# A change to a kernel

A Trainium2 kernel in raw Bass. Each change is traced through the code before it is run; then its result is given, and at the end why.

## The inputs

From the reference program:

~~~python
kernel_name = 'mk_macaron_d2_jaxref_r8_8a33c1'
~~~

The reference program's inputs, by name, type and shape:

~~~text
L0_attn_x: float32 [4, 512, 128]
L0_attn_in_proj_w: float32 [512, 128]
L0_attn_conv_w: float32 [256, 1, 4]
L0_attn_conv_b: float32 [256]
L0_attn_x_proj_w: float32 [33, 256]
L0_attn_dt_proj_w: float32 [256, 1]
L0_attn_dt_proj_b: float32 [256]
L0_attn_A_log: float32 [256, 16]
L0_attn_D: float32 [256]
L0_attn_out_proj_w: float32 [128, 256]
L0_ffn_w1_w: float32 [512, 128]
L0_ffn_w1_s: float32 [512]
L0_ffn_w2_w: float32 [512, 128]
L0_ffn_w2_s: float32 [512]
L0_ffn_h1_w: float32 [512, 512]
L0_ffn_h1_s: float32 [512]
L0_ffn_h2_w: float32 [512, 512]
L0_ffn_h2_s: float32 [512]
L0_ffn_w3_w: float32 [128, 512]
L0_ffn_w3_s: float32 [128]
L1_attn_Wq: float32 [128, 1024]
L1_attn_bq: float32 [1024]
L1_attn_Wkv: float32 [128, 256]
L1_attn_bkv: float32 [256]
L1_attn_Wo: float32 [1024, 128]
L1_ffn_gate_w: float32 [64, 128]
L1_ffn_gate_bias: float32 [64]
L1_ffn_Wg: float32 [64, 88, 128]
L1_ffn_Wu: float32 [64, 88, 128]
L1_ffn_Wd: float32 [64, 128, 88]
L1_ffn_Sg: float32 [176, 128]
L1_ffn_Su: float32 [176, 128]
L1_ffn_Sd: float32 [128, 176]
~~~

## The kernel

This version passes the check below. Parts that the changes do not touch are left out, as marked.

~~~python
from contextlib import ExitStack
import numpy as np
import concourse.bass as bass
from concourse import mybir
P = 128
T = 512
NB = 4
NT = T * NB
HID = 512
HC = HID // P
DS = 16
MC = 2
HEADS = 8
E, I = 64, 88
NG = 8
CH = E * I // P
PAIRS = CH // 2
NTT = NT // P
EPS = 1e-5
NEG = -1e30
GONE = -3e38
F32 = mybir.dt.float32
F32R = mybir.dt.float32r
ACT = mybir.ActivationFunctionType
ALU = mybir.AluOpType
AX = mybir.AxisListType.X
C_W1, C_W2, C_H1, C_H2, C_W3 = 0, 4, 8, 12, 16
C_CONV, C_CB, C_DTW, C_DTB, C_D = 17, 25, 27, 29, 31
C_ALOG, C_BQ, C_BK, C_EPS = 33, 65, 73, 74
NCOL = 75
R_GB, R_BV, NROW = 0, 64, 192
K_ID, K_MASK, K_PE, K_TIE, K_ID64, K_ID32, NCONST = 0, 128, 256, 768, 832, 896, 928
W_G, W_U, W_H1, W_H2, W_3, NW = 0, 512, 1024, 3072, 5120, 5632
M_IN, M_X, M_OUT, NM = 0, 512, 578, 834
A_Q, A_K, A_V, A_O, NA = 0, 1024, 1152, 1280, 2304
S_R, S_G, S_U, NS = 0, 64, 240, 416
def program(nc, d):
    ctx = ExitStack()
    with ctx:
        def keeper(stack):
            return lambda name, shape, dt=F32: stack.enter_context(nc.sbuf_tensor(name, shape, dt))
        def sem(name):
            return ctx.enter_context(nc.semaphore(name))
        sb = keeper(ctx)
        x = sb("x", [P, NT])
        xn_hi = sb("xn_hi", [P, NT], F32R)
        xn_lo = sb("xn_lo", [P, NT], F32R)
        ln_c = sb("ln_c", [P, NT])
        ln_t = sb("ln_t", [P, NT])
        cols = sb("cols", [P, NCOL])
# ... lines 51 to 87 left out
        with ExitStack() as layer:
# ... lines 89 to 111 left out
            with ExitStack() as s:
# ... lines 113 to 119 left out
                p32 = fb("p32", [P, 4, T])
                pt_hi, pt_lo = fb("pt_hi", [P, 3, T], F32R), fb("pt_lo", [P, 3, T], F32R)
                o_hi, o_lo = fb("o_hi", [P, 2, T], F32R), fb("o_lo", [P, 2, T], F32R)
                st = fb("st", [P, 2, 4, 4])
                maskr, idr = fb("maskr", [P, P], F32R), fb("idr", [P, P], F32R)
        ps = ctx.enter_context(nc.psum_tensor("ps", [P, 8, T], F32))
        ident = const[:, K_ID:K_ID + P]
# ... lines 127 to 136 left out
            def __init__(self, sems, base):
                self.sems, self.base = sems, base
            def __getitem__(self, name):
                return self.sems[name]
            def __call__(self, name, n):
                return self.sems[name], self.base[name] + n
        def group(tag, counts, runs):
            sems = {n: sem(f"{tag}_{n}") for n in counts}
            primed.extend(sems.values())
            return [Signals(sems, {n: 1 + k * c for n, c in counts.items()}) for k in range(runs)]
        primed, primed_all = [], sem("primed_all")
        TILES = 2 * NB + CH * NB
        ROUTE_STEPS = 26
        LN = group("ln", dict.fromkeys("mean centred squared var dev inv diag spread normed xn_hi xn_lo".split(), NB), 6)
# ... lines 151 to 156 left out
        M, = group("mix", dict.fromkeys((
            "raw_in w_hi w_lo dt_w sel_set inproj zproj biased conv xc sz xc_hi xc_lo bcdt "
            "bc_hi bc_lo v nabs e ln dt du b_spread c_spread da db h c_copy hc y_sum ylin "
            "gated g_hi g_lo out x_new aexp bc_zero dt_b").split(), 0), 1)
        A, = group("att", dict.fromkeys((
            "mask xb_hi xb_lo kv k32 k_hi k_lo v32 v_hi v_lo qp q32 q_hi q_lo s "
            "mx nmx p inv pn pt pt_hi pt_lo o o_hi o_lo y x_new").split(), 0), 1)
        block = ctx.enter_context(nc.Block())
        def end_phase(eng):
            eng.drain().then_inc(phase_end, 1)
        def start_phase(eng, k):
            eng.wait_ge(phase_end, 4 * k)
        def cut(b):
            return slice(b * T, (b + 1) * T)
        def mm3(pe, out, w_hi, w_lo, x_hi, x_lo, start, stop):
            pe.matmul(out, w_hi, x_hi, start=start, stop=False, skip_group_check=True)
            pe.matmul(out, w_hi, x_lo, start=False, stop=False, skip_group_check=True)
            return pe.matmul(out, w_lo, x_hi, start=False, stop=stop, skip_group_check=True)
        def split_hi(act, hi, full):
            return act.activation(hi, full, ACT.Identity)
        def split_lo(eng, lo, full, hi):
            return eng.tensor_tensor(lo, full, hi.bitcast(F32), ALU.subtract)
        def ln_pe(pe, L):
            def mean(b):
                pe.matmul(ps[:, b, :], mean_w[:, :], x[:, cut(b)], start=True, stop=True).then_inc(L["mean"], 1)
            def var(b):
                pe.wait_ge(*L("squared", b + 1))
                for t in range(4):
                    tt = slice(b * T + t * P, b * T + (t + 1) * P)
                    last = pe.matmul(ps[:, 4 + b, t:t + 1], ln_t[:, tt], mean_w[:, 0:1], start=True, stop=True, skip_group_check=True)
                last.then_inc(L["var"], 1)
            def spread(b):
                pe.wait_ge(*L("diag", b + 1))
                pe.matmul(ps[:, 4 + b, :], mean_w[:, :], ln_t[:, cut(b)], start=True, stop=True).then_inc(L["spread"], 1)
            mean(0)
            mean(1)
# ... lines 193 to 202 left out
        def banks_free(pe, L):
            pe.wait_ge(*L("centred", NB))
            pe.wait_ge(*L("normed", NB))
        def ln_dve(dve, L):
            def centre(b):
                dve.wait_ge(*L("mean", b + 1))
                dve.tensor_tensor(ln_c[:, cut(b)], x[:, cut(b)], ps[:, b, :], ALU.subtract).then_inc(L["centred"], 1)
            def diagonal(b):
                r = rstd[:, 4 * b:4 * b + 4]
                dve.wait_ge(*L("dev", b + 1))
                dve.reciprocal(r, r).then_inc(L["inv"], 1)
                dve.wait_ge(*L("inv", b + 1))
                dve.scalar_tensor_tensor(ln_t[:, cut(b)].rearrange("p (t n) -> p t n", t=4), ident.unsqueeze(1).broadcast_to([P, 4, P]),
                                         float(P), r.unsqueeze(2).broadcast_to([P, 4, P]), ALU.mult, ALU.mult).then_inc(L["diag"], 1)
            def normalise(b):
                dve.wait_ge(*L("spread", b + 1))
                dve.tensor_tensor(ln_c[:, cut(b)], ln_c[:, cut(b)], ps[:, 4 + b, :], ALU.mult).then_inc(L["normed"], 1)
            centre(0)
            centre(1)
# ... lines 222 to 231 left out
        def ln_act(act, L):
            def square(b):
                act.wait_ge(*L("centred", b + 1))
                act.activation(ln_t[:, cut(b)], ln_c[:, cut(b)], ACT.Square).then_inc(L["squared"], 1)
            def deviation(b):
                act.wait_ge(*L("var", b + 1))
                act.activation(rstd[:, 4 * b:4 * b + 4], ps[:, 4 + b, 0:4], ACT.Sqrt, bias=cols[:, C_EPS:C_EPS + 1]).then_inc(L["dev"], 1)
            def high(b):
                act.wait_ge(*L("normed", b + 1))
                split_hi(act, xn_hi[:, cut(b)], ln_c[:, cut(b)]).then_inc(L["xn_hi"], 1)
            square(0)
            square(1)
# ... lines 244 to 299 left out
            def split(i, layer_, o):
                q = 4 * layer_ + o
                dve.tensor_copy(hid_hi[:, layer_, o, :], f_h[:, o, :]).then_inc(S["hid_hi"], 1)
                dve.wait_ge(*S("hid_hi", 12 * i + q + 1))
                split_lo(dve, hid_lo[:, layer_, o, :], f_h[:, o, :], hid_hi[:, layer_, o, :]).then_inc(S["hid_lo"], 1)
# ... lines 305 to 318 left out
                dve.scalar_tensor_tensor(x[:, blk], ps[:, 3, :], w3_half[:, :], x[:, blk], ALU.mult, ALU.add).then_inc(S["x_new"], 1)
# ... lines 320 to 479 left out
                dve.tensor_tensor(x[:, blk], x[:, blk], ps[:, 6, :], ALU.add).then_inc(M["x_new"], 1)
# ... lines 481 to 488 left out
        SHARED = 2 * NB
        PER = 2 * NB
# ... lines 491 to 644 left out
        def moe_dve(dve, S):
# ... lines 646 to 650 left out
            NGT = NTT * NG
# ... lines 652 to 655 left out
            def out_of(tile, lo, n):
                return tile[:, lo:lo + NGT * n].rearrange("p (g k) -> p g k", k=n)
# ... lines 658 to 711 left out
            def gate(t, buf, rows_):
                dve.wait_ge(*S("up", t + 1))
                dve.wait_ge(*S("silu", t + 1))
                if not (isinstance(t, int) and t < 2):
                    dve.wait_ge(*S("weighted", t - 1))
                dve.tensor_tensor(e_p[0:rows_, buf % 2, :], e_s[0:rows_, buf, :], ps[0:rows_, 5, :], ALU.mult).then_inc(S["gated"], 1)
                dve.wait_ge(*S("gated", t + 1))
                if not (isinstance(t, int) and t < 4):
# ... lines 720 to 723 left out
            with dve.Fori(0, PAIRS) as i:
                for j in range(PER):
                    t = PER * i + SHARED + j
                    gate(t, j % 4, P)
                    dve.wait_ge(*S("spread", PER * i + j + 1))
                    dve.tensor_tensor(e_h[:, j % 4, :], e_p[:, j % 2, :], ps[:, 6, :], ALU.mult).then_inc(S["weighted"], 1)
            for b in range(NB):
                dve.wait_ge(*S("down", SHARED + PER * (PAIRS - 1) + NB + b + 1))
                dve.scalar_tensor_tensor(x[:, cut(b)], ps[:, b, :], 0.5, x[:, cut(b)], ALU.mult, ALU.add).then_inc(S["x_new"], 1)
        def moe_load_small(sp, S):
            sp.dma_start(s_raw[:, :], d["l1_small"]).then_inc(S["small_in"], 16)
            sp.dma_start(sd_raw[:, :, :], d["sd"]).then_inc(S["small_in"], 16)
# ... lines 736 to 747 left out
        SCALE = float(P) ** -0.5
        S_AT = {0: (1, 384), 1: (2, 0), 2: (1, 0), 3: (0, 0)}
        PT_AT = {0: (3, 0), 1: (4, 0), 2: (2, 256), 3: (4, 384)}
        def scores_at(r):
            bank, lo = S_AT[r]
            return ps[:, bank, lo:lo + P * (r + 1)]
        S_BANKS = ((3,), (2, 0), (1,))
        PT_UNITS = ((3, 0, T), (4, 0, T), (2, 256, 256))
        PT_PART = {0: (0, 0), 1: (1, 0), 2: (2, 0), 3: (1, 384)}
        def pt_psum(unit):
            bank, lo, n = PT_UNITS[unit]
            return ps[:, bank, lo:lo + n]
        def pt_at(kb):
            bank, lo = PT_AT[kb]
            return ps[:, bank, lo:lo + T - P * kb]
        def att_pe(pe, L):
            def q_proj(i, h):
                pe.wait_ge(*A("q32", 8 * i + h))
                w = slice(A_Q + h * P, A_Q + (h + 1) * P)
                mm3(pe, ps[:, 5, :], ah[:, w], al[:, w], xb_hi[:, :], xb_lo[:, :], True, True).then_inc(A["qp"], 1)
            def score(i, h):
                pe.wait_ge(*A("q_lo", 8 * i + h + 1))
                pe.wait_ge(*A("p", 4 * (8 * i + h)))
                for bank, tiles in enumerate(S_BANKS):
                    if bank == 2:
                        pe.wait_ge(*A("pt_lo", 3 * (8 * i + h)))
                    for r in tiles:
                        n = P * (r + 1)
                        q = slice(r * P, n)
                        out = scores_at(r)
                        pe.matmul(out, q_hi[:, h % 2, q], k_hi[:, 0:n], start=True, stop=False, skip_group_check=True)
                        pe.matmul(out, q_hi[:, h % 2, q], k_lo[:, 0:n], start=False, stop=False, skip_group_check=True)
                        pe.matmul(out, q_lo[:, h % 2, q], k_hi[:, 0:n], start=False, stop=False, skip_group_check=True)
                        last = pe.matmul(out[:, r * P:n], idr[:, :], maskr[:, :], start=False, stop=True, skip_group_check=True)
                    last.then_inc(A["s"], 1)
            def turn(i, h):
                pe.wait_ge(*A("pn", 4 * (8 * i + h) + 4))
                pe.wait_ge(*A("pt_lo", 3 * (8 * i + h)))
                for tiles in ((0,), (1, 3), (2,)):
                    for kb in tiles:
                        for r in range(kb, 4):
                            last = pe.transpose(pt_at(kb)[:, (r - kb) * P:(r - kb + 1) * P], p32[:, r, kb * P:(kb + 1) * P], ident)
                    last.then_inc(A["pt"], 1)
            def values(i, h):
                pe.wait_ge(*A("o_lo", 8 * i + h))
                for kb in range(4):
                    unit, lo = PT_PART[kb]
                    if kb < 3:
                        pe.wait_ge(*A("pt_lo", 3 * (8 * i + h) + kb + 1))
                    n = T - kb * P
                    last = mm3(pe, ps[:, 6, kb * P:T], v_hi[:, kb, :], v_lo[:, kb, :], pt_hi[:, unit, lo:lo + n],
                               pt_lo[:, unit, lo:lo + n], kb == 0, kb == 3)
                last.then_inc(A["o"], 1)
            def out_proj(i, h):
                pe.wait_ge(*A("o_lo", 8 * i + h + 1))
                if h == 0:
                    pe.wait_ge(*A("x_new", i))
                w = slice(A_O + h * P, A_O + (h + 1) * P)
                mm3(pe, ps[:, 7, :], ah[:, w], al[:, w], o_hi[:, h % 2, :], o_lo[:, h % 2, :], h == 0, h == HEADS - 1)\
                    .then_inc(A["y"], 1)
            pe.wait_ge(*A("mask", 2))
            pe.wait_ge(a_lo, 1)
            banks_free(pe, L)
            with pe.Fori(0, NB) as i:
                pe.wait_ge(*A("xb_lo", i + 1))
                pe.wait_ge(*A("q32", 8 * i))
                pe.wait_ge(*A("o_lo", 8 * i))
                w = slice(A_K, A_K + P)
                mm3(pe, ps[:, 5, :], ah[:, w], al[:, w], xb_hi[:, :], xb_lo[:, :], True, True).then_inc(A["kv"], 1)
                w = slice(A_V, A_V + P)
                for t in range(4):
                    tt = slice(t * P, (t + 1) * P)
                    out = ps[:, 6, tt]
                    pe.matmul(out, xb_hi[:, tt], ah[:, w], start=True, stop=False, skip_group_check=True)
                    pe.matmul(out, xb_hi[:, tt], al[:, w], start=False, stop=False, skip_group_check=True)
                    last = pe.matmul(out, xb_lo[:, tt], ah[:, w], start=False, stop=True, skip_group_check=True)
                last.then_inc(A["kv"], 1)
                pe.wait_ge(*A("k32", i + 1))
                q_proj(i, 0)
                pe.wait_ge(*A("k_lo", i + 1))
                pe.wait_ge(*A("v_lo", i + 1))
                score(i, 0)
                for h in range(HEADS):
                    if h + 1 < HEADS:
                        q_proj(i, h + 1)
                    turn(i, h)
                    if h + 1 < HEADS:
                        score(i, h + 1)
                    if h:
                        out_proj(i, h - 1)
                    values(i, h)
                out_proj(i, HEADS - 1)
        def att_act(act):
            with act.Fori(0, NB) as i:
                def q_high(h):
                    act.wait_ge(*A("q32", 8 * i + h + 1))
                    act.wait_ge(*A("s", 3 * (8 * i + (h - 1 if h >= 2 else 0))))
                    split_hi(act, q_hi[:, h % 2, :], q32[:, h % 2, :]).then_inc(A["q_hi"], 1)
                def probs(h):
                    act.wait_ge(*A("nmx", 8 * i + h + 1))
                    act.wait_ge(*A("pt", 3 * (8 * i + h)))
                    for r in (3, 2, 0, 1):
                        act.activation(p32[:, r, 0:P * (r + 1)], scores_at(r), ACT.Exp, scale=SCALE, bias=st[:, h % 2, 1, r:r + 1],
                                       accum_out=st[:, h % 2, 2, r:r + 1]).then_inc(A["p"], 1)
                def o_high(h):
                    act.wait_ge(*A("o", 8 * i + h + 1))
                    act.wait_ge(*A("y", 8 * i + (h - 1 if h >= 2 else 0)))
                    act.activation(o_hi[:, h % 2, :], ps[:, 6, :], ACT.Identity).then_inc(A["o_hi"], 1)
                act.wait_ge(*A("k32", i + 1))
                split_hi(act, k_hi[:, :], kv32[:, 0, :]).then_inc(A["k_hi"], 1)
                act.wait_ge(*A("v32", i + 1))
                act.activation(v_hi[:, :, :].rearrange("p t n -> p (t n)"), kv32[:, 1, :], ACT.Identity).then_inc(A["v_hi"], 1)
                q_high(0)
                probs(0)
                for h in range(HEADS):
                    if h:
                        o_high(h - 1)
                    if h + 1 < HEADS:
                        q_high(h + 1)
                    for unit, (_, _, n) in enumerate(PT_UNITS):
                        act.wait_ge(*A("pt", 3 * (8 * i + h) + unit + 1))
                        act.wait_ge(*A("o", 8 * i + h))
                        act.activation(pt_hi[:, unit, 0:n], pt_psum(unit), ACT.Identity).then_inc(A["pt_hi"], 1)
                    if h + 1 < HEADS:
                        probs(h + 1)
                o_high(HEADS - 1)
        def att_dve(dve, L):
            dve.tensor_copy(idr[:, :], ident).then_inc(A["mask"], 1)
            dve.tensor_copy(maskr[:, :], const[:, K_MASK:K_MASK + P]).then_inc(A["mask"], 1)
            pe_t = const[:, K_PE:K_PE + T]
            with dve.Fori(0, NB) as i:
                blk = bass.ds(i * T, T)
                def q_full(h):
                    dve.wait_ge(*A("qp", 8 * i + h + 1))
                    dve.wait_ge(*A("q_lo", 8 * i + (h - 1 if h >= 2 else 0)))
                    dve.scalar_tensor_tensor(q32[:, h % 2, :], ps[:, 5, :], cols[:, C_BQ + h:C_BQ + h + 1], pe_t,
                                             ALU.add, ALU.add).then_inc(A["q32"], 1)
                def maxima(h):
                    for r in (3, 2, 0, 1):
                        dve.wait_ge(*A("s", 3 * (8 * i + h) + {3: 1, 2: 2, 0: 2, 1: 3}[r]))
                        dve.tensor_reduce(st[:, h % 2, 0, r:r + 1], scores_at(r), AX, ALU.max).then_inc(A["mx"], 1)
                    dve.wait_ge(*A("mx", 4 * (8 * i + h) + 4))
                    dve.tensor_scalar(st[:, h % 2, 1, :], st[:, h % 2, 0, :], -SCALE, None, ALU.mult).then_inc(A["nmx"], 1)
                def o_low(h):
                    dve.wait_ge(*A("o_hi", 8 * i + h + 1))
                    split_lo(dve, o_lo[:, h % 2, :], ps[:, 6, :], o_hi[:, h % 2, :]).then_inc(A["o_lo"], 1)
                dve.wait_ge(*L("xn_lo", NB))
                dve.wait_ge(*A("qp", 8 * i))
                dve.tensor_copy(xb_hi[:, :], xn_hi[:, blk].bitcast(F32)).then_inc(A["xb_hi"], 1)
                dve.wait_ge(*A("xb_hi", i + 1))
                dve.tensor_copy(xb_lo[:, :], xn_lo[:, blk].bitcast(F32)).then_inc(A["xb_lo"], 1)
                dve.wait_ge(*A("kv", 2 * i + 1))
                dve.scalar_tensor_tensor(kv32[:, 0, :], ps[:, 5, :], cols[:, C_BK:C_BK + 1], pe_t, ALU.add, ALU.add).then_inc(A["k32"], 1)
                dve.wait_ge(*A("kv", 2 * i + 2))
                dve.tensor_tensor(kv32[:, 1, :].rearrange("p (t n) -> p t n", t=4), ps[:, 6, :].rearrange("p (t n) -> p t n", t=4),
                                  rows[:, R_BV:R_BV + P].unsqueeze(1).broadcast_to([P, 4, P]), ALU.add).then_inc(A["v32"], 1)
                q_full(0)
                maxima(0)
                for h in range(HEADS):
                    if h:
                        o_low(h - 1)
                    if h + 1 < HEADS:
                        q_full(h + 1)
                    dve.wait_ge(*A("p", 4 * (8 * i + h) + 4))
                    dve.reciprocal(st[:, h % 2, 3, :], st[:, h % 2, 2, :]).then_inc(A["inv"], 1)
                    dve.wait_ge(*A("inv", 8 * i + h + 1))
                    for r in range(4):
                        n = P * (r + 1)
                        dve.tensor_scalar(p32[:, r, 0:n], p32[:, r, 0:n], st[:, h % 2, 3, r:r + 1], None, ALU.mult).then_inc(A["pn"], 1)
                    for unit, (_, _, n) in enumerate(PT_UNITS):
                        dve.wait_ge(*A("pt_hi", 3 * (8 * i + h) + unit + 1))
                        split_lo(dve, pt_lo[:, unit, 0:n], pt_psum(unit), pt_hi[:, unit, 0:n]).then_inc(A["pt_lo"], 1)
                    if h + 1 < HEADS:
                        maxima(h + 1)
                o_low(HEADS - 1)
                dve.wait_ge(*A("y", 8 * i + 8))
                dve.tensor_tensor(x[:, blk], x[:, blk], ps[:, 7, :], ALU.add).then_inc(A["x_new"], 1)
        def att_pool(pool):
            with pool.Fori(0, NB) as i:
                pool.wait_ge(*A("k_hi", i + 1))
                split_lo(pool, k_lo[:, :], kv32[:, 0, :], k_hi[:, :]).then_inc(A["k_lo"], 1)
                pool.wait_ge(*A("v_hi", i + 1))
                split_lo(pool, v_lo[:, :, :].rearrange("p t n -> p (t n)"), kv32[:, 1, :],
                         v_hi[:, :, :].rearrange("p t n -> p (t n)")).then_inc(A["v_lo"], 1)
                for h in range(HEADS):
                    pool.wait_ge(*A("q_hi", 8 * i + h + 1))
                    split_lo(pool, q_lo[:, h % 2, :], q32[:, h % 2, :], q_hi[:, h % 2, :]).then_inc(A["q_lo"], 1)
        FFN_CUTS = (W_G, W_H1, W_H2, NW)
        @block.sync
        def _(sp):
            sp.dma_start(x[:, 0:T], d["x"][:, 0:T]).then_inc(loaded, 16)
            sp.dma_start(x[:, T:NT], d["x"][:, T:NT]).then_inc(loaded, 16)
            sp.dma_start(cols[:, :], d["cols"]).then_inc(loaded, 16)
            for k in range(3):
                w = slice(FFN_CUTS[k], FFN_CUTS[k + 1])
                sp.dma_start(w_raw[:, w], d["ffn"][:, w]).then_inc(ffn_in[k], 16)
            sp.dma_start(const[:, :], d["const"]).then_inc(loaded, 16)
            sp.dma_start(rows[:, :], d["rows"]).then_inc(loaded, 16)
            sp.wait_ge(primed_all, 1)
            start_phase(sp, 1)
            sp.dma_start(m_raw[:, 0:NM], d["mixer"]).then_inc(M["raw_in"], 16)
            start_phase(sp, 3)
            moe_load_small(sp, E1)
            sp.dma_start(a_raw[:, :], d["attn"]).then_inc(a_in, 16)
            moe_load(sp, E1)
            start_phase(sp, 5)
            moe_load_small(sp, E2)
            moe_load(sp, E2)
            start_phase(sp, 6)
            sp.dma_start(d["out"], x[:, :]).then_inc(stored, 16)
            sp.wait_ge(stored, 16)
        @block.tensor
        def _(pe):
            pe.wait_ge(primed_all, 1)
            pe.wait_ge(ones_set, 1)
            pe.wait_ge(loaded, 80)
            ln_pe(pe, LN[0])
            pe.wait_ge(w_split, 4)
            ffn_pe(pe, F1, LN[0])
            end_phase(pe)
            start_phase(pe, 1)
            ln_pe(pe, LN[1])
            mix_pe(pe, LN[1])
            end_phase(pe)
            start_phase(pe, 2)
            ln_pe(pe, LN[2])
            ffn_pe(pe, F2, LN[2])
            end_phase(pe)
            start_phase(pe, 3)
            ln_pe(pe, LN[3])
            moe_pe(pe, E1, LN[3])
            end_phase(pe)
            start_phase(pe, 4)
            ln_pe(pe, LN[4])
            att_pe(pe, LN[4])
            end_phase(pe)
            start_phase(pe, 5)
            ln_pe(pe, LN[5])
            moe_pe(pe, E2, LN[5])
            end_phase(pe)
        @block.scalar
        def _(act):
            act.wait_ge(primed_all, 1)
            act.wait_ge(loaded, 80)
            act.wait_ge(ones_set, 3)
            ln_act(act, LN[0])
            act.wait_ge(ffn_in[2], 16)
            split_hi(act, wh[:, W_H2:NW], w_raw[:, W_H2:NW]).then_inc(w_hi_c, 1)
            ffn_act(act, F1)
            end_phase(act)
            start_phase(act, 1)
            act.wait_ge(*M("raw_in", 16))
            split_hi(act, mh[:, :], m_raw[:, 0:NM]).then_inc(M["w_hi"], 1)
            ln_act(act, LN[1])
            mix_act(act)
            end_phase(act)
            start_phase(act, 2)
            ln_act(act, LN[2])
            ffn_act(act, F2)
            end_phase(act)
            start_phase(act, 3)
            moe_act(act, E1)
            ln_act(act, LN[3])
            act.wait_ge(a_in, 16)
            split_hi(act, ah[:, :], a_raw[:, :]).then_inc(a_hi, 1)
            moe_act_tiles(act, E1)
            end_phase(act)
            start_phase(act, 4)
            ln_act(act, LN[4])
            att_act(act)
            end_phase(act)
            start_phase(act, 5)
            moe_act(act, E2)
            ln_act(act, LN[5])
            moe_act_tiles(act, E2)
            end_phase(act)
        @block.vector
        def _(dve):
            dve.wait_ge(primed_all, 1)
            dve.memset(mean_w[:, :], 1.0 / P).then_inc(ones_set, 1)
            dve.wait_ge(loaded, 80)
            dve.tensor_scalar(w3_half[:, :], cols[:, C_W3:C_W3 + 1], 0.5, None, ALU.mult).then_inc(ones_set, 1)
            dve.memset(cols[:, C_EPS:C_EPS + 1], EPS).then_inc(ones_set, 1)
            dve.wait_ge(ones_set, 3)
            for k in range(2):
                w = slice(FFN_CUTS[k], FFN_CUTS[k + 1])
                dve.wait_ge(ffn_in[k], 16)
                dve.tensor_copy(wh[:, w], w_raw[:, w]).then_inc(w_split, 1)
                dve.wait_ge(w_split, 2 * k + 1)
                split_lo(dve, wl[:, w], w_raw[:, w], wh[:, w]).then_inc(w_split, 1)
            ln_dve(dve, LN[0])
            ffn_dve(dve, F1)
            end_phase(dve)
            start_phase(dve, 1)
            ln_dve(dve, LN[1])
            mix_dve(dve)
            end_phase(dve)
            start_phase(dve, 2)
            ln_dve(dve, LN[2])
            ffn_dve(dve, F2)
            end_phase(dve)
            start_phase(dve, 3)
            ln_dve(dve, LN[3])
            moe_dve(dve, E1)
            end_phase(dve)
            start_phase(dve, 4)
            ln_dve(dve, LN[4])
            att_dve(dve, LN[4])
            end_phase(dve)
            start_phase(dve, 5)
            ln_dve(dve, LN[5])
            moe_dve(dve, E2)
            end_phase(dve)
        @block.gpsimd
        def _(pool):
            for signal in primed:
                pool.sem_inc(signal, 1)
            pool.sem_inc(primed_all, 1)
            ln_pool(pool, LN[0])
            pool.wait_ge(w_hi_c, 1)
            split_lo(pool, wl[:, W_H2:NW], w_raw[:, W_H2:NW], wh[:, W_H2:NW]).then_inc(w_split_c, 1)
            end_phase(pool)
            start_phase(pool, 1)
            pool.memset(bc[4 * DS:P, :].bitcast(F32), 0.0).then_inc(M["bc_zero"], 1)
            pool.wait_ge(*M("bc_zero", 1))
            pool.wait_ge(*M("w_hi", 1))
            split_lo(pool, ml[:, :], m_raw[:, 0:NM], mh[:, :]).then_inc(M["w_lo"], 1)
            ln_pool(pool, LN[1])
            mix_pool(pool)
            end_phase(pool)
            start_phase(pool, 2)
            ln_pool(pool, LN[2])
            end_phase(pool)
            start_phase(pool, 3)
            moe_pool(pool, E1)
            ln_pool(pool, LN[3])
            pool.wait_ge(a_hi, 1)
            split_lo(pool, al[:, :], a_raw[:, :], ah[:, :]).then_inc(a_lo, 1)
            moe_pool_tiles(pool, E1)
            end_phase(pool)
            start_phase(pool, 4)
            ln_pool(pool, LN[4])
            att_pool(pool)
            end_phase(pool)
            start_phase(pool, 5)
            moe_pool(pool, E2)
            ln_pool(pool, LN[5])
            moe_pool_tiles(pool, E2)
            end_phase(pool)
def constants():
    k = np.zeros((P, NCONST), np.float32)
    p = np.arange(P)
    k[:, K_ID:K_ID + P] = np.eye(P)
    k[:, K_MASK:K_MASK + P] = np.where(p[None, :] > p[:, None], NEG, 0.0)
    inv_freq = np.exp(np.float32(-np.log(10000.0)) * np.arange(0, P, 2, dtype=np.float32) / np.float32(P))
    ang = np.arange(T, dtype=np.float32)[:, None] * inv_freq.astype(np.float32)[None, :]
    k[0::2, K_PE:K_PE + T] = np.sin(ang).T
# ... lines 1105 to 1111 left out
def kernel(**a):
# ... lines 1113 to 1116 left out
    def chunks(w):
        return w.reshape(-1, P, w.shape[-1]).transpose(1, 0, 2).reshape(P, -1)
    def column(v):
        return v.reshape(-1, P).T
# ... lines 1121 to 1142 left out
    d = {k[3:]: nc.dram_tensor(k, v.shape, F32, kind="ExternalInput").ap() for k, v in arrays.items()}
    d["out"] = nc.dram_tensor("out", (P, NT), F32, kind="ExternalOutput").ap()
# ... lines 1145 to 1148 left out
~~~

## The check

Each version is built for the chip and then run in the instruction-level simulator with its race detector on. The run must end, and the outputs must be finite and agree with the reference within bounds. A version can fail by a data race, a semaphore race, a deadlock, NaN or inf, wrong values, a read of memory that it has not written, or a refusal by the build. The simulator fills memory that was never written with NaN and refuses most reads of bytes that still belong to an earlier tile.

## Change 1, to the kernel above

~~~diff
--- before.py
+++ after.py
@@ -17,7 +17,7 @@
 PAIRS = CH // 2
 NTT = NT // P
 EPS = 1e-5
-NEG = -1e30
+MASKED = 1e30
 GONE = -3e38
 F32 = mybir.dt.float32
 F32R = mybir.dt.float32r
@@ -120,7 +120,9 @@
                 p32 = fb("p32", [P, 4, T])
                 pt_hi, pt_lo = fb("pt_hi", [P, 3, T], F32R), fb("pt_lo", [P, 3, T], F32R)
                 o_hi, o_lo = fb("o_hi", [P, 2, T], F32R), fb("o_lo", [P, 2, T], F32R)
-                st = fb("st", [P, 2, 4, 4])
+                o32 = fb("o32", [P, T])
+                k_add = fb("k_add", [P, T])
+                st = fb("st", [P, 2, 3, 4])
                 maskr, idr = fb("maskr", [P, P], F32R), fb("idr", [P, P], F32R)
         ps = ctx.enter_context(nc.psum_tensor("ps", [P, 8, T], F32))
         ident = const[:, K_ID:K_ID + P]
@@ -159,8 +161,8 @@
             "bc_hi bc_lo v nabs e ln dt du b_spread c_spread da db h c_copy hc y_sum ylin "
             "gated g_hi g_lo out x_new aexp bc_zero dt_b").split(), 0), 1)
         A, = group("att", dict.fromkeys((
-            "mask xb_hi xb_lo kv k32 k_hi k_lo v32 v_hi v_lo qp q32 q_hi q_lo s "
-            "mx nmx p inv pn pt pt_hi pt_lo o o_hi o_lo y x_new").split(), 0), 1)
+            "mask k_add xb_hi xb_lo kp vp k32 k_hi k_lo v32 v_hi v_lo qp q32 q_hi q_lo s "
+            "min p inv pn pt pt_hi pt_lo o o32 o_hi o_lo y x_new").split(), 0), 1)
         block = ctx.enter_context(nc.Block())
         def end_phase(eng):
             eng.drain().then_inc(phase_end, 1)
@@ -748,55 +750,85 @@
         SCALE = float(P) ** -0.5
         S_AT = {0: (1, 384), 1: (2, 0), 2: (1, 0), 3: (0, 0)}
         PT_AT = {0: (3, 0), 1: (4, 0), 2: (2, 256), 3: (4, 384)}
+        ORDER = (3, 2, 0, 1)
         def scores_at(r):
             bank, lo = S_AT[r]
             return ps[:, bank, lo:lo + P * (r + 1)]
-        S_BANKS = ((3,), (2, 0), (1,))
-        PT_UNITS = ((3, 0, T), (4, 0, T), (2, 256, 256))
+        PT_UNITS = (((2,), 2, 256, 2), ((1, 3), 1, T, 4), ((0,), 0, T, 4))
         PT_PART = {0: (0, 0), 1: (1, 0), 2: (2, 0), 3: (1, 384)}
-        def pt_psum(unit):
-            bank, lo, n = PT_UNITS[unit]
-            return ps[:, bank, lo:lo + n]
         def pt_at(kb):
             bank, lo = PT_AT[kb]
             return ps[:, bank, lo:lo + T - P * kb]
+        def pt_psum(unit):
+            (kb, *_), _, n, _ = PT_UNITS[unit]
+            bank, lo = PT_AT[kb]
+            return ps[:, bank, lo:lo + n]
         def att_pe(pe, L):
-            def q_proj(i, h):
-                pe.wait_ge(*A("q32", 8 * i + h))
+            def k_proj(i, blk, first=False):
+                if not first:
+                    pe.wait_ge(*A("q32", 8 * i - 2))
+                w = slice(A_K, A_K + P)
+                mm3(pe, ps[:, 5, :], ah[:, w], al[:, w], xn_hi[:, blk], xn_lo[:, blk], True, True).then_inc(A["kp"], 1)
+            def v_proj(i, x_hi, x_lo, first=False):
+                if not first:
+                    pe.wait_ge(*A("xb_lo", i))
+                    pe.wait_ge(*A("p", 32 * i - 3))
+                w = slice(A_V, A_V + P)
+                for t in range(4):
+                    tt = slice(t * P, (t + 1) * P)
+                    out = ps[:, 0, tt]
+                    pe.matmul(out, x_hi[:, tt], ah[:, w], start=True, stop=False, skip_group_check=True)
+                    pe.matmul(out, x_hi[:, tt], al[:, w], start=False, stop=False, skip_group_check=True)
+                    last = pe.matmul(out, x_lo[:, tt], ah[:, w], start=False, stop=True, skip_group_check=True)
+                last.then_inc(A["vp"], 1)
+            def q_proj(i, blk, h):
+                if h == 0:
+                    pe.wait_ge(*A("k32", i + 1))
+                else:
+                    pe.wait_ge(*A("q32", 8 * i + h))
                 w = slice(A_Q + h * P, A_Q + (h + 1) * P)
-                mm3(pe, ps[:, 5, :], ah[:, w], al[:, w], xb_hi[:, :], xb_lo[:, :], True, True).then_inc(A["qp"], 1)
-            def score(i, h):
-                pe.wait_ge(*A("q_lo", 8 * i + h + 1))
-                pe.wait_ge(*A("p", 4 * (8 * i + h)))
-                for bank, tiles in enumerate(S_BANKS):
-                    if bank == 2:
-                        pe.wait_ge(*A("pt_lo", 3 * (8 * i + h)))
-                    for r in tiles:
-                        n = P * (r + 1)
-                        q = slice(r * P, n)
-                        out = scores_at(r)
-                        pe.matmul(out, q_hi[:, h % 2, q], k_hi[:, 0:n], start=True, stop=False, skip_group_check=True)
-                        pe.matmul(out, q_hi[:, h % 2, q], k_lo[:, 0:n], start=False, stop=False, skip_group_check=True)
-                        pe.matmul(out, q_lo[:, h % 2, q], k_hi[:, 0:n], start=False, stop=False, skip_group_check=True)
-                        last = pe.matmul(out[:, r * P:n], idr[:, :], maskr[:, :], start=False, stop=True, skip_group_check=True)
-                    last.then_inc(A["s"], 1)
+                mm3(pe, ps[:, 5, :], ah[:, w], al[:, w], xn_hi[:, blk], xn_lo[:, blk], True, True).then_inc(A["qp"], 1)
+            def score(i, h, first=False):
+                g = 8 * i + h
+                if h == 0:
+                    pe.wait_ge(*A("k_lo", i + 1))
+                    pe.wait_ge(*A("v32", i + 1))
+                pe.wait_ge(*A("q_lo", g + 1))
+                for k, r in enumerate(ORDER):
+                    if not first and r != 0:
+                        pe.wait_ge(*A("p", 4 * g - 4 + {3: 1, 2: 3, 1: 4}[r]))
+                        if r == 1:
+                            pe.wait_ge(*A("pt_lo", 3 * g - 2))
+                    n = P * (r + 1)
+                    q = slice(r * P, n)
+                    out = scores_at(r)
+                    pe.matmul(out, q_hi[:, h % 2, q], k_hi[:, 0:n], start=True, stop=False, skip_group_check=True)
+                    pe.matmul(out, q_hi[:, h % 2, q], k_lo[:, 0:n], start=False, stop=False, skip_group_check=True)
+                    pe.matmul(out, q_lo[:, h % 2, q], k_hi[:, 0:n], start=False, stop=False, skip_group_check=True)
+                    last = pe.matmul(out[:, r * P:n], idr[:, :], maskr[:, :], start=False, stop=True, skip_group_check=True)
+                    if r != 2:
+                        last.then_inc(A["s"], 1)
             def turn(i, h):
-                pe.wait_ge(*A("pn", 4 * (8 * i + h) + 4))
-                pe.wait_ge(*A("pt_lo", 3 * (8 * i + h)))
-                for tiles in ((0,), (1, 3), (2,)):
+                g = 8 * i + h
+                pe.wait_ge(*A("p", 4 * g + 4))
+                pe.wait_ge(*A("pt_lo", 3 * g))
+                for tiles, _, _, need in PT_UNITS:
+                    pe.wait_ge(*A("pn", 4 * g + need))
                     for kb in tiles:
                         for r in range(kb, 4):
                             last = pe.transpose(pt_at(kb)[:, (r - kb) * P:(r - kb + 1) * P], p32[:, r, kb * P:(kb + 1) * P], ident)
                     last.then_inc(A["pt"], 1)
             def values(i, h):
-                pe.wait_ge(*A("o_lo", 8 * i + h))
+                g = 8 * i + h
+                if h == 0:
+                    pe.wait_ge(*A("v_lo", i + 1))
+                pe.wait_ge(*A("o32", g))
+                pe.wait_ge(*A("pt_lo", 3 * g + 3))
                 for kb in range(4):
-                    unit, lo = PT_PART[kb]
-                    if kb < 3:
-                        pe.wait_ge(*A("pt_lo", 3 * (8 * i + h) + kb + 1))
+                    part, lo = PT_PART[kb]
                     n = T - kb * P
-                    last = mm3(pe, ps[:, 6, kb * P:T], v_hi[:, kb, :], v_lo[:, kb, :], pt_hi[:, unit, lo:lo + n],
-                               pt_lo[:, unit, lo:lo + n], kb == 0, kb == 3)
+                    last = mm3(pe, ps[:, 6, kb * P:T], v_hi[:, kb, :], v_lo[:, kb, :], pt_hi[:, part, lo:lo + n],
+                               pt_lo[:, part, lo:lo + n], kb == 0, kb == 3)
                 last.then_inc(A["o"], 1)
             def out_proj(i, h):
                 pe.wait_ge(*A("o_lo", 8 * i + h + 1))
@@ -805,133 +837,202 @@
                 w = slice(A_O + h * P, A_O + (h + 1) * P)
                 mm3(pe, ps[:, 7, :], ah[:, w], al[:, w], o_hi[:, h % 2, :], o_lo[:, h % 2, :], h == 0, h == HEADS - 1)\
                     .then_inc(A["y"], 1)
+            def heads(i, last):
+                blk, following = bass.ds(i * T, T), bass.ds((i + 1) * T, T)
+                for h in range(HEADS):
+                    if h:
+                        score(i, h)
+                        values(i, h - 1)
+                    if h < HEADS - 2:
+                        q_proj(i, blk, h + 2)
+                    elif h == HEADS - 2 and not last:
+                        k_proj(i + 1, following)
+                    elif not last:
+                        q_proj(i + 1, following, 0)
+                    if h >= 2:
+                        out_proj(i, h - 2)
+                    turn(i, h)
+                if not last:
+                    v_proj(i + 1, xb_hi, xb_lo)
+                out_proj(i, HEADS - 2)
+                values(i, HEADS - 1)
+                if not last:
+                    q_proj(i + 1, following, 1)
+                    score(i + 1, 0)
+                out_proj(i, HEADS - 1)
             pe.wait_ge(*A("mask", 2))
             pe.wait_ge(a_lo, 1)
             banks_free(pe, L)
-            with pe.Fori(0, NB) as i:
-                pe.wait_ge(*A("xb_lo", i + 1))
-                pe.wait_ge(*A("q32", 8 * i))
-                pe.wait_ge(*A("o_lo", 8 * i))
-                w = slice(A_K, A_K + P)
-                mm3(pe, ps[:, 5, :], ah[:, w], al[:, w], xb_hi[:, :], xb_lo[:, :], True, True).then_inc(A["kv"], 1)
-                w = slice(A_V, A_V + P)
-                for t in range(4):
-                    tt = slice(t * P, (t + 1) * P)
-                    out = ps[:, 6, tt]
-                    pe.matmul(out, xb_hi[:, tt], ah[:, w], start=True, stop=False, skip_group_check=True)
-                    pe.matmul(out, xb_hi[:, tt], al[:, w], start=False, stop=False, skip_group_check=True)
-                    last = pe.matmul(out, xb_lo[:, tt], ah[:, w], start=False, stop=True, skip_group_check=True)
-                last.then_inc(A["kv"], 1)
-                pe.wait_ge(*A("k32", i + 1))
-                q_proj(i, 0)
-                pe.wait_ge(*A("k_lo", i + 1))
-                pe.wait_ge(*A("v_lo", i + 1))
-                score(i, 0)
-                for h in range(HEADS):
-                    if h + 1 < HEADS:
-                        q_proj(i, h + 1)
-                    turn(i, h)
-                    if h + 1 < HEADS:
-                        score(i, h + 1)
-                    if h:
-                        out_proj(i, h - 1)
-                    values(i, h)
-                out_proj(i, HEADS - 1)
+            pe.wait_ge(*L("xn_lo", NB))
+            k_proj(0, cut(0), True)
+            v_proj(0, xn_hi[:, 0:T], xn_lo[:, 0:T], True)
+            q_proj(0, cut(0), 0)
+            q_proj(0, cut(0), 1)
+            score(0, 0, True)
+            with pe.Fori(0, NB - 1) as i:
+                heads(i, False)
+            heads(NB - 1, True)
         def att_act(act):
-            with act.Fori(0, NB) as i:
-                def q_high(h):
-                    act.wait_ge(*A("q32", 8 * i + h + 1))
-                    act.wait_ge(*A("s", 3 * (8 * i + (h - 1 if h >= 2 else 0))))
-                    split_hi(act, q_hi[:, h % 2, :], q32[:, h % 2, :]).then_inc(A["q_hi"], 1)
-                def probs(h):
-                    act.wait_ge(*A("nmx", 8 * i + h + 1))
-                    act.wait_ge(*A("pt", 3 * (8 * i + h)))
-                    for r in (3, 2, 0, 1):
-                        act.activation(p32[:, r, 0:P * (r + 1)], scores_at(r), ACT.Exp, scale=SCALE, bias=st[:, h % 2, 1, r:r + 1],
-                                       accum_out=st[:, h % 2, 2, r:r + 1]).then_inc(A["p"], 1)
-                def o_high(h):
-                    act.wait_ge(*A("o", 8 * i + h + 1))
-                    act.wait_ge(*A("y", 8 * i + (h - 1 if h >= 2 else 0)))
-                    act.activation(o_hi[:, h % 2, :], ps[:, 6, :], ACT.Identity).then_inc(A["o_hi"], 1)
+            def k_high(i):
                 act.wait_ge(*A("k32", i + 1))
+                act.wait_ge(*A("s", 24 * i))
                 split_hi(act, k_hi[:, :], kv32[:, 0, :]).then_inc(A["k_hi"], 1)
+            def v_high(i):
                 act.wait_ge(*A("v32", i + 1))
+                act.wait_ge(*A("o", 8 * i))
                 act.activation(v_hi[:, :, :].rearrange("p t n -> p (t n)"), kv32[:, 1, :], ACT.Identity).then_inc(A["v_hi"], 1)
-                q_high(0)
-                probs(0)
+            def q_high(i, h, first=False):
+                g = 8 * i + h
+                act.wait_ge(*A("q32", g + 1))
+                if not first:
+                    act.wait_ge(*A("s", 3 * g - 3))
+                split_hi(act, q_hi[:, h % 2, :], q32[:, h % 2, :]).then_inc(A["q_hi"], 1)
+            def probs(i, h):
+                g = 8 * i + h
+                act.wait_ge(*A("pt", 3 * g))
+                for k, r in enumerate(ORDER):
+                    act.wait_ge(*A("min", 4 * g + (1, 3, 3, 4)[k]))
+                    act.activation(p32[:, r, 0:P * (r + 1)], scores_at(r), ACT.Exp, scale=-1.0, bias=st[:, h % 2, 0, r:r + 1],
+                                   accum_out=st[:, h % 2, 1, r:r + 1]).then_inc(A["p"], 1)
+            def output(i, h):
+                g = 8 * i + h
+                act.wait_ge(*A("o", g + 1))
+                act.wait_ge(*A("o_lo", g))
+                act.activation(o32[:, :], ps[:, 6, :], ACT.Identity).then_inc(A["o32"], 1)
+                act.wait_ge(*A("o32", g + 1))
+                act.wait_ge(*A("y", max(g - 1, 0) if isinstance(g, int) else (g - 1 if h else g)))
+                split_hi(act, o_hi[:, h % 2, :], o32[:, :]).then_inc(A["o_hi"], 1)
+            def heads(i, last):
                 for h in range(HEADS):
                     if h:
-                        o_high(h - 1)
-                    if h + 1 < HEADS:
-                        q_high(h + 1)
-                    for unit, (_, _, n) in enumerate(PT_UNITS):
+                        probs(i, h)
+                        output(i, h - 1)
+                    if h < HEADS - 2:
+                        q_high(i, h + 2)
+                    elif h == HEADS - 1 and not last:
+                        k_high(i + 1)
+                        q_high(i + 1, 0)
+                    for unit, (_, part, n, _) in enumerate(PT_UNITS):
                         act.wait_ge(*A("pt", 3 * (8 * i + h) + unit + 1))
                         act.wait_ge(*A("o", 8 * i + h))
-                        act.activation(pt_hi[:, unit, 0:n], pt_psum(unit), ACT.Identity).then_inc(A["pt_hi"], 1)
-                    if h + 1 < HEADS:
-                        probs(h + 1)
-                o_high(HEADS - 1)
+                        act.activation(pt_hi[:, part, 0:n], pt_psum(unit), ACT.Identity).then_inc(A["pt_hi"], 1)
+                output(i, HEADS - 1)
+                if not last:
+                    v_high(i + 1)
+                    q_high(i + 1, 1)
+                    probs(i + 1, 0)
+            k_high(0)
+            q_high(0, 0, True)
+            v_high(0)
+            q_high(0, 1, True)
+            probs(0, 0)
+            with act.Fori(0, NB - 1) as i:
+                heads(i, False)
+            heads(NB - 1, True)
         def att_dve(dve, L):
             dve.tensor_copy(idr[:, :], ident).then_inc(A["mask"], 1)
             dve.tensor_copy(maskr[:, :], const[:, K_MASK:K_MASK + P]).then_inc(A["mask"], 1)
             pe_t = const[:, K_PE:K_PE + T]
-            with dve.Fori(0, NB) as i:
-                blk = bass.ds(i * T, T)
-                def q_full(h):
-                    dve.wait_ge(*A("qp", 8 * i + h + 1))
-                    dve.wait_ge(*A("q_lo", 8 * i + (h - 1 if h >= 2 else 0)))
-                    dve.scalar_tensor_tensor(q32[:, h % 2, :], ps[:, 5, :], cols[:, C_BQ + h:C_BQ + h + 1], pe_t,
-                                             ALU.add, ALU.add).then_inc(A["q32"], 1)
-                def maxima(h):
-                    for r in (3, 2, 0, 1):
-                        dve.wait_ge(*A("s", 3 * (8 * i + h) + {3: 1, 2: 2, 0: 2, 1: 3}[r]))
-                        dve.tensor_reduce(st[:, h % 2, 0, r:r + 1], scores_at(r), AX, ALU.max).then_inc(A["mx"], 1)
-                    dve.wait_ge(*A("mx", 4 * (8 * i + h) + 4))
-                    dve.tensor_scalar(st[:, h % 2, 1, :], st[:, h % 2, 0, :], -SCALE, None, ALU.mult).then_inc(A["nmx"], 1)
-                def o_low(h):
-                    dve.wait_ge(*A("o_hi", 8 * i + h + 1))
-                    split_lo(dve, o_lo[:, h % 2, :], ps[:, 6, :], o_hi[:, h % 2, :]).then_inc(A["o_lo"], 1)
-                dve.wait_ge(*L("xn_lo", NB))
-                dve.wait_ge(*A("qp", 8 * i))
-                dve.tensor_copy(xb_hi[:, :], xn_hi[:, blk].bitcast(F32)).then_inc(A["xb_hi"], 1)
-                dve.wait_ge(*A("xb_hi", i + 1))
-                dve.tensor_copy(xb_lo[:, :], xn_lo[:, blk].bitcast(F32)).then_inc(A["xb_lo"], 1)
-                dve.wait_ge(*A("kv", 2 * i + 1))
-                dve.scalar_tensor_tensor(kv32[:, 0, :], ps[:, 5, :], cols[:, C_BK:C_BK + 1], pe_t, ALU.add, ALU.add).then_inc(A["k32"], 1)
-                dve.wait_ge(*A("kv", 2 * i + 2))
-                dve.tensor_tensor(kv32[:, 1, :].rearrange("p (t n) -> p t n", t=4), ps[:, 6, :].rearrange("p (t n) -> p t n", t=4),
+            dve.tensor_scalar(k_add[:, :], pe_t, cols[:, C_BK:C_BK + 1], -SCALE, ALU.add, ALU.mult).then_inc(A["k_add"], 1)
+            dve.wait_ge(*A("k_add", 1))
+            def k_full(i):
+                dve.wait_ge(*A("kp", i + 1))
+                dve.wait_ge(*A("k_lo", i))
+                dve.scalar_tensor_tensor(kv32[:, 0, :], ps[:, 5, :], -SCALE, k_add[:, :], ALU.mult, ALU.add).then_inc(A["k32"], 1)
+            def v_full(i):
+                dve.wait_ge(*A("vp", i + 1))
+                dve.wait_ge(*A("v_lo", i))
+                dve.tensor_tensor(kv32[:, 1, :].rearrange("p (t n) -> p t n", t=4), ps[:, 0, :].rearrange("p (t n) -> p t n", t=4),
                                   rows[:, R_BV:R_BV + P].unsqueeze(1).broadcast_to([P, 4, P]), ALU.add).then_inc(A["v32"], 1)
-                q_full(0)
-                maxima(0)
+            def q_full(i, h, first=False):
+                g = 8 * i + h
+                dve.wait_ge(*A("qp", g + 1))
+                if not first:
+                    dve.wait_ge(*A("q_lo", g - 1))
+                dve.scalar_tensor_tensor(q32[:, h % 2, :], ps[:, 5, :], cols[:, C_BQ + h:C_BQ + h + 1], pe_t,
+                                         ALU.add, ALU.add).then_inc(A["q32"], 1)
+            def minima(i, h):
+                for r in ORDER:
+                    dve.wait_ge(*A("s", 3 * (8 * i + h) + {3: 1, 2: 2, 0: 2, 1: 3}[r]))
+                    dve.tensor_reduce(st[:, h % 2, 0, r:r + 1], scores_at(r), AX, ALU.min).then_inc(A["min"], 1)
+            def normalise(i, h):
+                g = 8 * i + h
+                for half, tiles in enumerate(((3, 2), (0, 1))):
+                    lo = min(tiles)
+                    dve.wait_ge(*A("p", 4 * g + 2 * half + 2))
+                    dve.reciprocal(st[:, h % 2, 2, lo:lo + 2], st[:, h % 2, 1, lo:lo + 2]).then_inc(A["inv"], 1)
+                    dve.wait_ge(*A("inv", 2 * g + half + 1))
+                    for r in tiles:
+                        n = P * (r + 1)
+                        dve.tensor_scalar(p32[:, r, 0:n], p32[:, r, 0:n], st[:, h % 2, 2, r:r + 1], None, ALU.mult).then_inc(A["pn"], 1)
+            def heads(i, last):
+                blk = bass.ds(i * T, T) if not last else cut(i)
                 for h in range(HEADS):
                     if h:
-                        o_low(h - 1)
-                    if h + 1 < HEADS:
-                        q_full(h + 1)
-                    dve.wait_ge(*A("p", 4 * (8 * i + h) + 4))
-                    dve.reciprocal(st[:, h % 2, 3, :], st[:, h % 2, 2, :]).then_inc(A["inv"], 1)
-                    dve.wait_ge(*A("inv", 8 * i + h + 1))
-                    for r in range(4):
-                        n = P * (r + 1)
-                        dve.tensor_scalar(p32[:, r, 0:n], p32[:, r, 0:n], st[:, h % 2, 3, r:r + 1], None, ALU.mult).then_inc(A["pn"], 1)
-                    for unit, (_, _, n) in enumerate(PT_UNITS):
+                        minima(i, h)
+                    normalise(i, h)
+                    if h < HEADS - 2:
+                        q_full(i, h + 2)
+                    elif h == HEADS - 2 and not last:
+                        k_full(i + 1)
+                    elif not last:
+                        q_full(i + 1, 0)
+                    for unit, (_, part, n, _) in enumerate(PT_UNITS):
                         dve.wait_ge(*A("pt_hi", 3 * (8 * i + h) + unit + 1))
-                        split_lo(dve, pt_lo[:, unit, 0:n], pt_psum(unit), pt_hi[:, unit, 0:n]).then_inc(A["pt_lo"], 1)
-                    if h + 1 < HEADS:
-                        maxima(h + 1)
-                o_low(HEADS - 1)
+                        split_lo(dve, pt_lo[:, part, 0:n], pt_psum(unit), pt_hi[:, part, 0:n]).then_inc(A["pt_lo"], 1)
+                if not last:
+                    v_full(i + 1)
+                    q_full(i + 1, 1)
+                    minima(i + 1, 0)
                 dve.wait_ge(*A("y", 8 * i + 8))
                 dve.tensor_tensor(x[:, blk], x[:, blk], ps[:, 7, :], ALU.add).then_inc(A["x_new"], 1)
+            k_full(0)
+            q_full(0, 0, True)
+            v_full(0)
+            q_full(0, 1, True)
+            minima(0, 0)
+            with dve.Fori(0, NB - 1) as i:
+                heads(i, False)
+            heads(NB - 1, True)
         def att_pool(pool):
-            with pool.Fori(0, NB) as i:
+            def k_low(i):
                 pool.wait_ge(*A("k_hi", i + 1))
                 split_lo(pool, k_lo[:, :], kv32[:, 0, :], k_hi[:, :]).then_inc(A["k_lo"], 1)
+            def v_low(i):
                 pool.wait_ge(*A("v_hi", i + 1))
                 split_lo(pool, v_lo[:, :, :].rearrange("p t n -> p (t n)"), kv32[:, 1, :],
                          v_hi[:, :, :].rearrange("p t n -> p (t n)")).then_inc(A["v_lo"], 1)
+            def q_low(i, h):
+                pool.wait_ge(*A("q_hi", 8 * i + h + 1))
+                split_lo(pool, q_lo[:, h % 2, :], q32[:, h % 2, :], q_hi[:, h % 2, :]).then_inc(A["q_lo"], 1)
+            def o_low(i, h):
+                pool.wait_ge(*A("o_hi", 8 * i + h + 1))
+                split_lo(pool, o_lo[:, h % 2, :], o32[:, :], o_hi[:, h % 2, :]).then_inc(A["o_lo"], 1)
+            def heads(i, last):
                 for h in range(HEADS):
-                    pool.wait_ge(*A("q_hi", 8 * i + h + 1))
-                    split_lo(pool, q_lo[:, h % 2, :], q32[:, h % 2, :], q_hi[:, h % 2, :]).then_inc(A["q_lo"], 1)
+                    if h:
+                        o_low(i, h - 1)
+                    if h < HEADS - 2:
+                        q_low(i, h + 2)
+                    elif h == HEADS - 1 and not last:
+                        k_low(i + 1)
+                        q_low(i + 1, 0)
+                    if h == 1 and not last:
+                        pool.wait_ge(*A("vp", i + 1))
+                        pool.tensor_copy(xb_hi[:, :], xn_hi[:, bass.ds((i + 1) * T, T)].bitcast(F32)).then_inc(A["xb_hi"], 1)
+                    if h == 3 and not last:
+                        pool.tensor_copy(xb_lo[:, :], xn_lo[:, bass.ds((i + 1) * T, T)].bitcast(F32)).then_inc(A["xb_lo"], 1)
+                o_low(i, HEADS - 1)
+                if not last:
+                    v_low(i + 1)
+                    q_low(i + 1, 1)
+            k_low(0)
+            q_low(0, 0)
+            v_low(0)
+            q_low(0, 1)
+            with pool.Fori(0, NB - 1) as i:
+                heads(i, False)
+            heads(NB - 1, True)
         FFN_CUTS = (W_G, W_H1, W_H2, NW)
         @block.sync
         def _(sp):
@@ -1098,7 +1199,7 @@
     k = np.zeros((P, NCONST), np.float32)
     p = np.arange(P)
     k[:, K_ID:K_ID + P] = np.eye(P)
-    k[:, K_MASK:K_MASK + P] = np.where(p[None, :] > p[:, None], NEG, 0.0)
+    k[:, K_MASK:K_MASK + P] = np.where(p[None, :] > p[:, None], MASKED, 0.0)
     inv_freq = np.exp(np.float32(-np.log(10000.0)) * np.arange(0, P, 2, dtype=np.float32) / np.float32(P))
     ang = np.arange(T, dtype=np.float32)[:, None] * inv_freq.astype(np.float32)[None, :]
     k[0::2, K_PE:K_PE + T] = np.sin(ang).T
~~~

### Trace

1. Hunks in order.
- `NEG` becomes `MASKED = 1e30`.
- New SBUF `o32`, `k_add` ([P,T] fp32, 2 KiB each); `st` becomes [P,2,3,4].
- Semaphores: `kv` splits into `kp`, `vp`; `mx nmx` become `min`; `k_add`, `o32` are new.
- `ORDER`; `PT_UNITS` becomes (tiles, part, n, need); `pt_psum` unit 0 is bank 2 cols 256:512, unit 1 bank 4, unit 2 bank 3.
- PE: K and Q read `xn_hi/xn_lo[:, blk]`; V goes to bank 0; new waits; prologue, `Fori(0,3)`, last block peeled.
- ACT: Exp with `scale=-1.0` and the minimum as bias; `output` goes through `o32`.
- DVE: `k_add`, keys scaled by `-SCALE`, `minima`, `normalise` in halves.
- POOL: takes `o_low` and the `xb` copies.
- `constants`: mask sign.

2. Arithmetic. `kv32[0] = ps*(-SCALE) + (pe_t+bk)*(-SCALE)`, so s' = -SCALE·q·k, plus 1e30 where masked. Exp(-s' + min s') equals exp(SCALE·s - max); masked entries give 0. The `st` indices 0 (min), 1 (sum), 2 (inverse) agree between ACT and DVE. `PT_PART` {0:(0,0), 1:(1,0), 2:(2,0), 3:(1,384)} matches part 0 = kb 0, part 1 = kb 1 and 3, part 2 = kb 2. The values agree.

3. Counts. Write g = 8i+h. A semaphore's base is 1 (`1 + k * c`). Per head: s 3, p/min/pn 4, pt/pt_hi/pt_lo 3, inv 2. Can a wait go below base? `score(0,1)` asks p at 1, 3, 4 and pt_lo at 1. `q_high(0,2)` asks s 3, and `q_full(0,2)` asks q_lo 1. In `output(0,0)` inside the loop, h=0 gives y≥g=0. All are non-negative.

4. Is `y` in `output` reachable? With h=0 in the loop it needs y≥8i, which is `out_proj(i-1,7)`, the last PE step of the previous trip, needing o_lo 8i from POOL's earlier `o_low(i-1,7)`. It is reachable. With h≥1, y≥g-1 is `out_proj(h-2)`, issued at PE step h, while ACT runs `output(h)` at step h+1. It also frees slot `o_hi[h%2]`. In the peeled block, `output(3,0)` needs y 23, and the slot's last reader is `out_proj(2,6)`, which is y 23 exactly.

5. Deadlock, middle step h.
- PE runs score(h), values(h-1), q_proj(h+2), out_proj(h-2), turn(h).
- score needs p and pt_lo of head h-1, both from step h-1.
- q_proj(h+2) needs q32≥g+2, from `q_full(h+1)` in DVE step h-1.
- DVE `normalise(h)` needs `probs(h)`, which is ACT's first item and needs only `minima(h)`.
- ACT `output(h-1)` needs values(h-1). `q_high(h+2)` needs `q_full(h+2)`, which needs q_proj(h+2), issued before turn(h).
- turn(h) needs only p and pn, which come earlier.
No cycle forms.

6. Block boundary, i=0.
- `k_proj(1)` at h=6 waits for q32≥6 only, while bank 5 was last read by `q_full(0,7)` (q32=8). Is that a hazard? `q_full(0,7)` runs in DVE step 5, before the pt_lo splits of head 5. PE's `score(0,6)` waits for pt_lo≥16 and `values(0,5)` waits for `pt_lo` 3g+3=18, both before `k_proj`. The pt_lo increments come from later DVE instructions. The Trainium skill, PSUM page, states that the VectorE queue is strict FIFO and that engine-attached increments fire on completion. The instructions are also separated by waits, so bank 5 is free by then.
- `q_proj(1,0)` waits for k32≥2, and `q_proj(1,1)` for q32≥9.
- `k_high(1)` waits for s≥24, so all scores of block 0 are done. POOL `k_low(1)` follows k_hi 2, so `k_lo` is free too.
- `k_full(1)` waits for k_lo≥1, which implies both readers of `kv32[0]` are done.
- Tail: PE v_proj(1) needs xb_lo≥1 and p≥29. out_proj(6) needs o_lo 7, and values(7) needs pt_lo 24. q_proj(1,1) needs `q_full(1,0)` from DVE step 7. score(1,0) needs k_lo 2, v32 2 and q_lo 9.
- DVE `v_full(1)` needs vp 2. `q_full(1,1)` needs qp 10 and q_lo 8. `minima(1,0)` follows, then y 8.
- out_proj(7) needs o_lo 8, from POOL `o_low(0,7)`, which follows ACT `output(0,7)`, and that precedes `probs(1,0)`.
All of these waits are met in order.

7. Bank 0, now shared. `v_proj` waits for p≥32i-3=29, the Exp of r=3 in head 7, whose min wait covers DVE's read. `score(i,0)` waits for v32≥i+1 before overwriting. In the prologue `banks_free` covers the layer-norm reads.

8. Banks 1 and 2 in score.
- r=2 (bank 1, 0:384) waits for p 4g-1, the third Exp (r=0) of the previous head, so both bank 1 readers are done. r=0 follows in PE order.
- r=1 (bank 2, 0:256) waits for p 4g and pt_lo 3g-2, the unit 0 split, which is the last reader of bank 2.
- Is ACT ever on a bank together with DVE? Exp r=3 waits for min 1, and DVE moves on to bank 1. Exp r=2 and r=0 wait for min 3, and Exp r=1 waits for min 4.
- DVE reads bank 1 only after s 2, which r=0's last matmul gives.
No two engines meet on these banks.

9. turn.
- `p` 4g+4 frees bank 2 from the Exp, and pt_lo 3g frees banks 3 and 4.
- pn order is 3, 2, 0, 1. Unit 0 reads `p32` rows 2 and 3 and needs pn 2; the other units need 4.
- ACT reads bank 2 while PE writes banks 4 and 3.
- `pt_hi` writes wait for o≥g. `pt_lo` writes follow through pt_hi.
- `probs` waits for pt 3g, which implies pn of the previous head, so `p32` is free.

10. `o32` and bank 6. ACT writes `o32` after o_lo≥g, so POOL's read is done; that read came after o_hi g. ACT waits for `o32` g+1 before its own read. `values` waits for o32≥g before rewriting bank 6. `o_lo[h%2]` is ordered through o_hi and y. For h=0, `values` waits for v_lo. `v_high` waits for o≥8i.

11. q slots. `q_full(g)` waits for q_lo g-1, so head g-2 has been split. `q_high(g)` waits for s 3g-3, so score(g-2) is done. Parity holds across blocks because 8 is even.

12. `xb` copies. The copy at h=1 waits for vp≥i+1, so the previous v_proj has finished reading both. `xn` is visible through PE's `xn_lo` wait and vp. PE waits only on xb_lo. The Trainium skill, GPSIMD page, warns that Pool instructions are no barrier across cores. Each core still handles its own partitions and starts the next instruction only when it has finished its share of the one before, so xb_hi is complete when the later xb_lo increment fires. Nothing waits on `xb_hi`.

13. `st` and bank 7. `st[.,0]` of head g is rewritten at g+2, after DVE's p waits. The inverse is read after the inv wait. out_proj(i,0) waits for x_new≥i.

14. Legality. A register-offset `xn_hi[:, blk]` is now the moving operand of a matmul. v_proj keeps static stationary operands (`xb`, or the static `0:T` slice). The Trainium skill does not say whether the build accepts this. POOL touches no PSUM. The SBUF allocations and the total are left out; growth is about 4 KiB. `k_add` is written and waited on before `k_full`.

15. Weighing. No certain fault was found. The riskiest accesses are `k_proj` on bank 5 with `q32` 8i-2, closed through `pe.wait_ge(*A("pt_lo", 3 * g + 3))` and DVE queue order, and `v_proj` reading `xb_hi`, closed by `pe.wait_ge(*A("xb_lo", i))` with POOL order. The second rests on the detector honouring POOL's order: the later `xb_lo` increment has to cover the `xb_hi` copy. A build refusal for space or for the dynamic operand is a smaller risk. The forecast is a pass.

Verdict before the run: it passes the check (chance of passing: 66 in 100).

### Result

The version passed the check.

## Why change 1 passed

A near version failed with a data race:

~~~text
PsumBankConflict: PSUM bank conflict (core 0): Activation READ(ps) and the earlier DVE READ(ps) both use PSUM bank 1, partitions 0-31, and nothing orders them: the earlier instruction is DVE instruction #1107 and engine Activation is only synchronized with DVE instructions through #1106.
Prior Instruction I-6177 : DVE TensorReduce wait:S[att_s]>=3 out=[dt.float32@st_set:[[24, 128], [1, 1]]] in=[dt.float32@ps_set+896:[[4096, 128], [1, 128]]] op=AluOpType.min axis=AxisListType.X  update:S[att_min]++1
[cut]
~~~

From that version to this one:

~~~diff
--- before.py
+++ after.py
@@ -892,5 +892,5 @@
                 act.wait_ge(*A("pt", 3 * g))
                 for k, r in enumerate(ORDER):
-                    act.wait_ge(*A("min", 4 * g + k + 1))
+                    act.wait_ge(*A("min", 4 * g + (1, 3, 3, 4)[k]))
                     act.activation(p32[:, r, 0:P * (r + 1)], scores_at(r), ACT.Exp, scale=-1.0, bias=st[:, h % 2, 0, r:r + 1],
                                    accum_out=st[:, h % 2, 1, r:r + 1]).then_inc(A["p"], 1)
~~~

The tightest place is PSUM bank 1, which holds two score tiles: `S_AT` puts r=2 at columns 0:384 and r=0 at 384:512. The old `probs` waited on `nmx`, which came after all four reductions. The change waits per tile, so ScalarE's Exp overlaps VectorE's `minima`, whose `min` counts 1 to 4 follow `ORDER = (3, 2, 0, 1)`.

The rule comes from the message and from the Trainium skill, "PSUM — Partial Sum Buffer": two engines on one bank and quadrant collide, reads against reads and disjoint columns included. The line `act.wait_ge(*A("min", 4 * g + (1, 3, 3, 4)[k]))` keeps it: the Exp of r=2 waits for count 3, the r=0 reduction, after which VectorE has left bank 1.

The near version waited for `4 * g + k + 1`, which is count 2 at k=1. Its message names the reduction reading `ps_set+896`, that is 512+384, 128 columns: r=0. `att_s>=3` is base 1 plus 2, so head 0 of block 0. Activation was synchronized only through #1106, one short of #1107. The Activation instruction is cut from the message; the Exp of r=2 is the one that reads bank 1 after count 2, and its wait (k=1) is the only count that differs between the two versions. By the same page this overlap could raise `PSUM_COLLISION` on a chip (not run).

The trace in hindsight. Step 8 decided it: "Exp r=2 and r=0 wait for min 3" closes the bank 1 overlap that broke the near version. Step 15 ranked bank 5 and `xb_hi` as riskiest and left this line out.

Step 4 is false at h=1: "y≥g-1 is `out_proj(h-2)`, issued at PE step h". There y≥8i is `out_proj(i-1,7)`, from the previous block's tail, or the base value at i=0; the wait is still met. Step 5 is false twice in its "only": `probs(h)` also waits for `pt` 3g, and `turn(h)` also waits for `pt_lo` 3g. Both counts come from step h-1, so no cycle forms.

Step 14 rested on left-out allocations and an unknown build rule. The result settles, for this build and simulator, the space, the register-offset `xn_hi[:, blk]` operand and the same-engine order used in step 12. The chip was not run.

To carry over. When one wait on a whole group of PSUM reads is split into per-tile waits so that ScalarE and VectorE overlap, map each tile to its bank and check that each wait covers the other engine's last read of that bank, not only of the same columns.
